# A change to a kernel

A Trainium2 kernel in raw Bass. Each change is traced through the code before it is run; then its result is given, and at the end why.

## The inputs

From the reference program:

~~~python
kernel_name = 'mk_adj_preln_d2_adj_64_d6db37'
_drawn_inputs = setup_inputs
def setup_inputs(seed: int = 0):
    np.random.seed(seed)
    _w = jnp.asarray
    def _rec_inputs():
        import jax
        import jax.numpy as jnp
        _gk = jax.random.key(seed)
        x = -0.0005207 + 1.001 * jax.random.normal(jax.random.fold_in(_gk, 1), (16, 1024, 64), jnp.float32)
        _w = (1.0 + jnp.arange(1024, dtype=jnp.float32)) ** -0.5
        _w = _w / _w.mean()
        _pij = jnp.clip(0.00390625 * _w[:, None] * _w[None, :], 0.0, 1.0)
        _a = jax.random.uniform(jax.random.fold_in(_gk, 2), (16, 1024, 1024)) < _pij
        _a = jnp.logical_or(_a, jnp.eye(1024, dtype=bool))
        _af = _a.astype(jnp.float32)
        _af = _af * jax.random.uniform(jax.random.fold_in(_gk, 3), (16, 1024, 1024), jnp.float32, 0.05, 1)
        adj = _af
        _nm = jnp.ones((16, 1024), dtype=bool)
        nodemask = _nm
        return x, adj, nodemask
    x, adj, nodemask = _rec_inputs()
    def _L0_gnn_setup():
        import jax, jax.numpy as jnp
        import numpy as np
        key = jax.random.key(seed)
        k1, k2 = jax.random.split(key)
        B, N, D = (8, 4096, 64)
        x = jax.random.normal(k1, (B, N, D), dtype=jnp.float32)
        A = jax.random.uniform(k2, (B, N, N), dtype=jnp.float32)
        return {'x': x, 'A': A}
    _L0_gnn_all = _L0_gnn_setup()
    _L0_gnn_in = {k: v for k, v in _L0_gnn_all.items() if k in ()}
    del _L0_gnn_all
    def _L1_gnn_setup():
        import jax, jax.numpy as jnp
        import numpy as np
        B, N, C, H = (8, 512, 64, 128)
        T, K = (10, 2)
        TAUS = (0.25, 0.5, 0.75)
        WTS = (0.25, 0.5, 0.25)
        EPS_GIN = 0.0
        AVG_DEG = 32.0
        key = jax.random.key(seed)
        ks = jax.random.split(key, 6)
        x = jax.random.normal(ks[0], (B, N, C), jnp.float32)
        u = jax.random.uniform(ks[1], (B, N, N))
        a = u < AVG_DEG / N
        adj = jnp.maximum(a, jnp.swapaxes(a, 1, 2)).astype(jnp.float32)
        mask = jax.random.bernoulli(ks[2], 0.9, (B, N))
        W1 = jax.random.normal(ks[3], (C, H), jnp.float32) / np.float32(np.sqrt(C))
        b1 = jnp.zeros((H,), jnp.float32)
        W2 = jax.random.normal(ks[4], (H, C), jnp.float32) / np.float32(np.sqrt(H))
        b2 = jnp.zeros((C,), jnp.float32)
        return {'x': x, 'adj': adj, 'mask': mask, 'W1': W1, 'b1': b1, 'W2': W2, 'b2': b2}
    _L1_gnn_all = _L1_gnn_setup()
    _L1_gnn_in = {k: v for k, v in _L1_gnn_all.items() if k in ('W1', 'b1', 'W2', 'b2', )}
    del _L1_gnn_all
    return {
        "x": x,
        "adj": adj,
        "nodemask": nodemask,
        "L1_gnn_W1": _L1_gnn_in["W1"],
        "L1_gnn_b1": _L1_gnn_in["b1"],
        "L1_gnn_W2": _L1_gnn_in["W2"],
        "L1_gnn_b2": _L1_gnn_in["b2"],
    }
def setup_inputs(seed=0):
    import zlib
    import numpy as np
    out = dict(_drawn_inputs(seed))
    spreads = {'L1_gnn_b1': (0.0, 0.1), 'L1_gnn_b2': (0.0, 0.1)}
    factors = {}
    for name, (base, spread) in spreads.items():
        noise = np.random.default_rng([zlib.crc32(name.encode()), seed]).standard_normal(out[name].shape)
        drawn = base * np.exp(spread * noise) if base else spread * noise
        out[name] = jnp.asarray(drawn.astype(out[name].dtype))
    for name, factor in factors.items():
        out[name] = (out[name] * factor).astype(out[name].dtype)
    return out
~~~

## The kernel

This version passes the check below. Parts that the changes do not touch are left out, as marked.

~~~python
from contextlib import ExitStack
import concourse.bass as bass
from concourse import mybir
ALU = mybir.AluOpType
ACT = mybir.ActivationFunctionType
F32 = mybir.dt.float32
F16 = mybir.dt.float16
I32 = mybir.dt.int32
AX = mybir.AxisListType.X
B, N, C, H = 16, 1024, 64, 128
P = 128
T = N // P
NP = B // 2
# ... lines 14 to 33 stand in the diff
class Token:
    def __init__(self, lane):
        self.lane, self.used, self.value = lane, False, None
class DmaToken:
    def __init__(self, sem, value):
        self.sem, self.value, self.used = sem, value, True
class Lane:
    def __init__(self, sem):
        self.sem, self.ops = sem, []
    def do(self, fn, *waits):
        t = Token(self)
        for w in waits:
            if w is not None:
                w.used = True
        self.ops.append((fn, [w for w in waits if w is not None], t))
        return t
    def count(self):
        n = 0
        for _, _, t in self.ops:
# ... lines 53 to 55 left out
    def issue(self, eng):
        seen = {}
        for fn, waits, t in self.ops:
            for w in waits:
                sem = w.sem if isinstance(w, DmaToken) else w.lane.sem
                if seen.get(id(sem), 0) < w.value:
# ... lines 62 to 81 left out
def program(nc, x_d, adj_d, mask_d, w1_d, b1_d, w2_d, b2_d, cf_d, ch_d, out_d):
    with ExitStack() as ctx:
        def sb(name, shape, dt=F32):
            return ctx.enter_context(nc.sbuf_tensor(name, shape, dt))
        def sem(name):
            return ctx.enter_context(nc.semaphore(name))
        banks = {k: ctx.enter_context(nc.psum_tensor("ps" + k, [P, 512], F32))
                 for k in ("T0", "T1", "L", "S0", "S1", "G0", "G1", "M")}
        X = sb("X", [P, 2, 2, T, C])
        H0A = sb("H0A", [P, 2 * T, C + 1])
        XC = sb("XC", [P, 2 * T, C])
        H1 = sb("H1", [P, T, 2, C])
        HL = sb("HL", [P, 2, 2, T, C], F16)
        NADJ = 4
        ADJ = sb("ADJ", [P, NADJ, N])
        ADJT = sb("ADJT", [P, 2, 4, P])
        OHB = sb("OHB", [P, 16384], F16)
# ... lines 99 to 115 stand in the diff
        W1 = sb("W1", [P, H])
        W2 = sb("W2", [P, C])
        B1 = sb("B1", [P, 1])
        B2 = sb("B2", [1, C])
        MU8 = sb("MU8", [P, P], mybir.dt.uint8)
        MKF = SL[:, 0, 0:128]
        MK = sb("MK", [P, B * T])
# ... lines 123 to 128 stand in the diff
        s_adj = [sem(f"s_adj{i}") for i in range(NADJ)]
        s_x = [sem(f"s_x{i}") for i in range(2)]
        s_out = [sem(f"s_out{i}") for i in range(2)]
        s_c = sem("s_c")
        f_p, f_d, f_l = sem("f_p"), sem("f_d"), sem("f_l")
        idf = CF[:, CF_ID:CF_ID + P]
        def dma(dst, src, sm, value, *waits):
            SP.do(lambda e: Done(e.dma_start(dst, src).then_inc(sm, 16)), *waits)
# ... lines 137 to 141 left out
        def const(dst, src):
            nonlocal n_c
            n_c += 16
            return dma(dst, src, s_c, n_c)
        const(CF[:, :], cf_d)
        const(CH[:, :, :], ch_d)
        const(W1[0:C, :], w1_d)
        const(W1[C:P, :], w1_d)
        const(W2[:, :], w2_d)
        const(B1[:, :], b1_d.rearrange("(h o) -> h o", o=1))
# ... lines 152 to 158 stand in the diff
        free = {k: None for k in banks}
        free["M"] = t_mk
        adj_n, adj_free = 0, [None] * NADJ
        at_free = [None, None]
        st = {"T": 0, "S": 0, "G": 0, "AT": 0}
        def ring(kind):
            k = f"{kind}{st[kind] % 2}"
            st[kind] += 1
# ... lines 167 to 173 stand in the diff
            sums, mean, var, sd, rs = (ST[:, i, :] for i in range(5))
            bc = lambda v: v.unsqueeze(2).to_broadcast([P, 2 * T, C])
            sq = H0A[:, :, 0:C] if tag == 0 else H1[:, :, :, :].rearrange("p t b c -> p (t b) c")
            a = DV.do(lambda e: e.tensor_reduce(sums, src, AX, ALU.add), *waits)
            a = DV.do(lambda e: e.tensor_scalar(mean, sums, 1.0 / C, None, ALU.mult), a)
            a = DV.do(lambda e: e.tensor_tensor(XC[:, :, :], src, bc(mean), ALU.subtract), a)
            a = DV.do(lambda e: e.tensor_tensor(sq, XC[:, :, :], XC[:, :, :], ALU.mult), a)
            a = DV.do(lambda e: e.tensor_reduce(var, sq, AX, ALU.add), a)
            a = AC.do(lambda e: e.activation(sd, var, ACT.Sqrt, bias=CF[:, CF_EPS:CF_EPS + 1],
                                             scale=1.0 / C), a, c_all)
            a = DV.do(lambda e: e.reciprocal(rs, sd), a)
            for i, o in enumerate(outs):
                r = ST[:, 4, T * i:T * i + T].unsqueeze(2).to_broadcast([P, T, C])
                xc = XC[:, T * i:T * i + T, :]
                last = DV.do(lambda e, o=o, r=r, xc=xc: e.scalar_tensor_tensor(
                    out=o, in0=xc, scalar=0.0, in1=r, op0=ALU.max, op1=ALU.mult), a)
            return last
        def load_x(g):
            sl = g % 2
            t = None
            for i in range(2):
                t = dma(X[:, sl, i], x_d[2 * g + i].rearrange("(t p) c -> p t c", p=P), s_x[sl],
                        32 * (g // 2) + 16 * (i + 1), x_free[sl])
            x_ready[g] = t
        def prepare(g):
            nonlocal adj_n
            sl = g % 2
            if g == 0:
                load_x(0)
            xs = X[:, sl].rearrange("p b t c -> p (b t) c")
            t_h0 = layernorm_relu(xs, [H0A[:, T * i:T * i + T, 0:C] for i in range(2)],
                                  [x_ready[g], t_one, tok.get("h0_read"), tok.get("xc_read")], 0)
            yield
            for b in range(2):
                t_cum = []
                t_nei = []
                for t in range(T):
                    bt = 2 * g + b
                    k = adj_n % NADJ
                    adj_n += 1
                    got = dma(ADJ[:, k, :], adj_d[bt, t * P:t * P + P, :], s_adj[k],
                              16 * ((adj_n - 1) // NADJ + 1), *(adj_free[k] or ()))
# ... lines 216 to 225 stand in the diff
                        tok.get("oh_read") if b == 0 else tok.get("nei_read"))
                    t_cum.append(d3)
                    for hf in range(2):
                        bk = ring("T")
                        for j in range(4):
                            c0 = (4 * hf + j) * P
                            tp = PE.do(lambda e, bk=bk, j=j, a=a, c0=c0: e.transpose(
                                banks[bk][:, j * P:j * P + P], a[:, c0:c0 + P], idf),
                                got, c_all, free[bk] if j == 0 else None)
                        i2 = st["AT"] % 2
                        st["AT"] += 1
                        ev = AC.do(lambda e, bk=bk, i2=i2: e.activation(
                            ADJT[:, i2], banks[bk][:, :].rearrange("p (k n) -> p k n", n=P), ACT.Copy),
                            tp, at_free[i2])
                        free[bk] = ev
                        for j in range(4):
                            kt = 4 * hf + j
                            mm = PE.do(lambda e, i2=i2, j=j, kt=kt, b=b, t=t: e.matmul(
                                banks["L"][:, 65 * (t % 4):65 * (t % 4) + 65], ADJT[:, i2, j, :],
# ... lines 245 to 298 left out
                nd = POS[:, b]
                for k in range(T):
                    for ch in range(2):
                        bk = ring("S")
                        def score(e, bk=bk, k=k, ch=ch):
                            o = banks[bk]
                            for j in range(4):
# ... lines 306 to 312 left out
                                if t == k:
                                    e.matmul(oj, CH[:, CH_ID, :], CH[:, CH_ID, :], start=False,
                                             stop=False, skip_group_check=True)
                            return e.matmul(o[:, :], CH[:, CH_NEG, :],
                                            CUM[:, k * N + 512 * ch:k * N + 512 * ch + 512],
                                            start=False, stop=True, skip_group_check=True)
                        w = PE.do(score, t_rem, t_nei[-1], free[bk])
                        ndc = nd[:, k, 512 * ch:512 * ch + 512]
                        free[bk] = AC.do(lambda e, ndc=ndc, bk=bk: e.activation(ndc, banks[bk][:, :],
                                                                              ACT.Relu), w,
                                         tok.get("pos_read"))
                    if k % 4 == 3:
                        yield
                tok["nei_read"] = w
                t_nd = free[bk]
                for ch in range(2):
                    bk = ring("S")
                    cs = slice(512 * ch, 512 * ch + 512)
                    def total(e, bk=bk, cs=cs, nd=nd):
                        for k in range(T):
                            m = e.matmul(banks[bk][:, :], CH[:, CH_ONE, :], nd[:, k, cs],
# ... lines 334 to 348 stand in the diff
                            bias=CF[:, CF_BIASQ + q:CF_BIASQ + q + 1]), w, tok.get("rq_read"))
                    free[bk] = r
                    for q in range(3):
# ... lines 352 to 363 stand in the diff
                        bk = ring("S")
                        cs = slice(512 * ch, 512 * ch + 512)
                        def place(e, bk=bk, k=k, cs=cs, nd=nd):
                            for j in range(k + 1):
                                m = e.matmul(banks[bk][:, :], CH[:, CH_PRE if j == k else CH_ONE, :],
                                             nd[:, j, cs], start=(j == 0), stop=(j == k))
                            return m
                        w = PE.do(place, t_nd, free[bk])
                        free[bk] = AC.do(lambda e, k=k, cs=cs, bk=bk, nd=nd: e.activation(
                            nd[:, k, cs], banks[bk][:, :], ACT.Copy), w)
# ... lines 374 to 383 stand in the diff
            yield
            for i in range(2):
                h1, hi, lo = H1[:, :, i, :], HL[:, 0, i], HL[:, 1, i]
                w = AC.do(lambda e, h1=h1, hi=hi: e.activation(hi, h1, ACT.Copy, scale=HSCALE), t_h1,
                          tok.get("oh_read"))
# ... lines 389 to 411 stand in the diff
            io = SL[:, 6:8, :].rearrange("p a n -> p (a n)")[:, 0:N]
            u = SL[:, 8:10, :].rearrange("p a n -> p (a n)")[:, 0:N]
            u2 = SL[:, 10:12, :].rearrange("p a n -> p (a n)")[:, 0:N]
            def on_pe(e):
                flag = e.value_load(any_ap)
                with e.If(flag):
                    with e.Fori(0, N // 2) as i:
                        f = e.value_load(fl_ap[:, bass.ds(i, 1)])
                        with e.If(f):
                            for _ in range(2):
                                e.wait_ge(f_d, 1)
                                e.sem_clear(f_d)
                                for k in range(T):
                                    gb = (g0, g1)[k // 4]
                                    for b in range(2):
                                        mm = e.matmul(gb[C * b:C * b + C, (k % 4) * P:(k % 4) * P + P],
                                                      COL[:, b, k, :].to_broadcast([P, C]),
                                                      CH[:, CH_ID, :], start=(k % 4 == 0),
                                                      stop=(k % 4 == 3), skip_group_check=True)
                                mm.then_inc(f_p, 1)
                return e.nop()
            def on_dve(e):
                def link(ins):
                    ins.then_inc(f_l, 1)
                    e.wait_ge(f_l, 1)
# ... lines 437 to 442 stand in the diff
                        f = e.value_load(fl_ap[:, bass.ds(i, 1)])
                        with e.If(f):
                            for odd in range(2):
                                for b in range(2):
                                    link(e.tensor_copy(COL[:, b], POS[:, b, :, bass.ds(i * 2 + odd, 1)]))
                                e.sem_inc(f_d, 1)
                                e.wait_ge(f_p, 1)
                                e.sem_clear(f_p)
# ... lines 451 to 456 stand in the diff
                                    c3 = cur.rearrange("q (n o) -> q n o", o=1)
                                    n3 = nxt.rearrange("q (n o) -> q n o", o=1)
                                    a0, a1, ar = stage_views(c3, p, k)
                                    b0, b1, br = stage_views(n3, p, k)
                                    link(e.tensor_tensor(b0, a0, a1, ALU.min))
                                    link(e.tensor_tensor(b1, a0, a1, ALU.max))
                                    if ar is not None:
# ... lines 464 to 473 stand in the diff
                                    link(e.tensor_tensor(u, u, u2, ALU.min))
                                    link(e.tensor_scalar(u, u, 1.0, 0.0, ALU.add, ALU.max))
                                    link(e.scalar_tensor_tensor(out=wt, in0=u, scalar=WTS[q], in1=wt,
                                                                op0=ALU.mult, op1=ALU.add))
                                link(e.tensor_tensor(nxt, cur, wt, ALU.mult))
# ... lines 479 to 494 stand in the diff
            pass
        def gather(ci, lane0, w, d0, nd, my):
            n0 = CLASSES[ci][0] + lane0
            c = Chunk()
            c.cols = w * nd
# ... lines 500 to 506 stand in the diff
                    .rearrange("p (k c) -> p k c", k=T)
                ps = POS[:, b, :, n0:n0 + w]
                waits = (tok["pos", b], oh_free[r], tok["nei_read"])
                if ci == 0:
                    for k4 in range(2):
                        ov = oh[:, 4 * k4:4 * k4 + 4, :].rearrange("p k (d n) -> p k d n", n=w)
                        pv = ps[:, 4 * k4:4 * k4 + 4, :].unsqueeze(2).to_broadcast([P, 4, nd, w])
                        iv = CH[:, CH_IOTA, d0:d0 + nd].unsqueeze(1).unsqueeze(3)\
                            .to_broadcast([P, 4, nd, w])
                        for kk in range(4):
                            t = DV.do(lambda e, ov=ov, pv=pv, iv=iv, kk=kk: e.tensor_tensor(
                                ov[:, kk], pv[:, kk], iv[:, kk], ALU.is_equal), *waits, c_all)
                else:
                    for j in range(nd):
                        t = DV.do(lambda e, oh=oh, ps=ps, j=j, d=d0 + j, w=w: e.tensor_scalar(
                            oh[:, :, j * w:j * w + w], ps, float(N + 1 + d), None, ALU.is_equal), *waits)
                ohs.append(oh)
            def mms(e):
                for k in range(T):
                    for part in range(2):
                        for b in range(2):
                            m = e.matmul(banks[bk][C * b:C * b + C, 0:c.cols], HL[:, part, b, k, :],
                                         ohs[b][:, k, :], start=(k == 0 and part == 0),
                                         stop=(k == T - 1 and part == 1), skip_group_check=True)
                return m
            c.mm = PE.do(mms, t, tok["hl"], free[bk])
            oh_free[r] = c.mm
# ... lines 534 to 598 stand in the diff
            w = n1 - n0
# ... lines 600 to 606 stand in the diff
                free[bk] = t
# ... lines 608 to 629 stand in the diff
                layer = t
            my["sorted", 3] = (loc, layer)
            my["spare"] = [a for a, _ in spare]
        def weigh_last(my):
# ... lines 634 to 651 stand in the diff
                        t = DV.do(lambda e, zc=zc, n=n, lane0=lane0: e.tensor_tensor(
                            zc, banks["M"][:, n - 256 - lane0:n - lane0], H1T[:, n:n + 256], ALU.add), s_)
                    free["M"] = t
                    yield
            my["z1"] = t
        def finish(g, my):
# ... lines 658 to 664 stand in the diff
            tok["red_read"] = t
            any_ap = ANY[0:1, g:g + 1].bitcast(I32)
            def patch(e):
                def link(ins):
                    ins.then_inc(f_l, 1)
                    e.wait_ge(f_l, 1)
                    e.sem_clear(f_l)
                flag = e.value_load(any_ap)
# ... lines 673 to 687 stand in the diff
            for b in range(2):
                bm = "M"
                for ch in range(2):
                    bk = ring("S")
                    w = PE.do(lambda e, b=b, ch=ch, bk=bk: e.matmul(
                        banks[bk][:, :], W1[C * b:C * b + C, :], z[ch][C * b:C * b + C, :], start=True,
                        stop=True), t_z, free[bk])
                    a = AC.do(lambda e, bk=bk, ch=ch: e.activation(hid[ch], banks[bk][:, :], ACT.Relu,
                                                                  bias=B1[:, 0:1]), w, hr[ch], t_z)
                    free[bk] = a
                    def second(e, ch=ch, bm=bm):
                        for j in range(4):
                            o = banks[bm][:, (4 * ch + j) * C:(4 * ch + j) * C + C]
                            e.matmul(o, hid[ch][:, j * P:j * P + P], W2[:, :], start=(ch == 0 and j == 0),
                                     stop=False, skip_group_check=True)
                            m = e.matmul(o, CF[0:1, CF_ONE:CF_ONE + P], B2[0:1, :], start=False,
                                         stop=(ch == 1 and j == 3), skip_group_check=True)
                        return m
                    y = PE.do(second, a, free[bm])
                    hr[ch] = y
                mk = MK[:, (2 * g + b) * T:(2 * g + b) * T + T].unsqueeze(2).to_broadcast([P, T, C])
                tv = tmp.rearrange("p (t c) -> p t c", c=C)
                t = DV.do(lambda e, tv=tv, mk=mk, bm=bm: e.tensor_tensor(
                    tv, banks[bm][:, :].rearrange("p (t c) -> p t c", c=C), mk, ALU.mult), y,
                    tok.get("tmp_read"), t_z)
                free[bm] = t
                xv = X[:, sl, b]
                t = PO.do(lambda e, tv=tv, xv=xv: e.tensor_tensor(xv, xv, tv, ALU.add), t)
                tok["tmp_read"] = t
                out_n[sl] += 16
# ... lines 718 to 772 stand in the diff
        @block.tensor
        def _(e):
            PE.issue(e)
        @block.scalar
        def _(e):
            AC.issue(e)
        @block.vector
        def _(e):
            DV.issue(e)
        @block.gpsimd
        def _(e):
            PO.issue(e)
        @block.sync
        def _(e):
# ... lines 787 to 789 left out
def constants():
# ... lines 791 to 798 left out
    for i, (_, _, slots) in enumerate(CLASSES):
        cf[:, CF_CAP + i] = -slots
    cf[:, CF_ONE:CF_ONE + P] = 1.0
    ch = np.zeros((P, 7, P), np.float16)
# ... lines 803 to 810 left out
def kernel(x, adj, nodemask, L1_gnn_W1, L1_gnn_b1, L1_gnn_W2, L1_gnn_b2):
# ... lines 812 to 815 left out
    cf, ch = constants()
# ... lines 817 to 820 left out
    arrays, args = {}, []
    for name, a in given.items():
        a = np.ascontiguousarray(a)
        arrays[f"in_{name}"] = a
        args.append(nc.dram_tensor(f"in_{name}", a.shape, mybir.dt.from_np(a.dtype),
# ... lines 826 to 830 left out
~~~

## The check

Each version is built for the chip and then run in the instruction-level simulator with its race detector on. The run must end, and the outputs must be finite and agree with the reference within bounds. A version can fail by a data race, a semaphore race, a deadlock, NaN or inf, wrong values, a read of memory that it has not written, or a refusal by the build. The simulator fills memory that was never written with NaN and refuses most reads of bytes that still belong to an earlier tile.

## Change 1, to the kernel above

~~~diff
--- before.py
+++ after.py
@@ -14,20 +14,19 @@
 TAUS = (0.25, 0.5, 0.75)
 WTS = (0.25, 0.5, 0.25)
 HSCALE = 4096.0
-PAD = 65536.0
 BIG = 1.0e9
 NOMATCH = 9999.0
-CLASSES = [(0, 8, 128), (8, 80, 32), (80, 256, 16), (256, 1024, 12)]
-NET12 = [
-    [(0, 8), (1, 7), (2, 6), (3, 11), (4, 10), (5, 9)],
-    [(0, 1), (2, 5), (3, 4), (6, 9), (7, 8), (10, 11)],
-    [(0, 2), (1, 6), (5, 10), (9, 11)],
-    [(0, 3), (1, 2), (4, 6), (5, 7), (8, 11), (9, 10)],
-    [(1, 4), (3, 5), (6, 8), (7, 10)],
-    [(1, 3), (2, 5), (6, 9), (8, 10)],
-    [(2, 3), (4, 5), (6, 7), (8, 9)],
-    [(4, 6), (5, 7)],
-    [(3, 4), (5, 6), (7, 8)],
+PREP = 33
+CLASSES = [(0, 8, 128), (8, 80, 32), (80, 256, 16), (256, 1024, 11)]
+NET11 = [
+    [(0, 9), (1, 6), (2, 4), (3, 7), (5, 8)],
+    [(0, 1), (3, 5), (4, 10), (6, 9), (7, 8)],
+    [(1, 3), (2, 5), (4, 7), (8, 10)],
+    [(0, 4), (1, 2), (3, 7), (5, 9), (6, 8)],
+    [(0, 1), (2, 6), (4, 5), (7, 8), (9, 10)],
+    [(2, 4), (3, 6), (5, 7), (8, 9)],
+    [(1, 2), (3, 4), (5, 6), (7, 8)],
+    [(2, 3), (4, 5), (6, 7)],
 ]
 CF_ID, CF_BIASQ, CF_WQ, CF_EPS, CF_CAP, CF_ONE, CF_N = 0, 128, 131, 134, 135, 139, 267
 (CH_ID, CH_NEG, CH_PRE, CH_ONE, CH_OFF, CH_IOTA, CH_SEL) = range(7)
@@ -99,17 +98,18 @@
         NEI = OHB[:, 0:8192]
         CUM = OHB[:, 8192:16384]
         POS = sb("POS", [P, 2, T, N], F16)
-        NSL = 16
+        NSL = 15
         SL = sb("SL", [P, NSL, 768])
         SA = sb("SA", [P, 16 * 176])
         SB = sb("SB", [P, 16 * 176])
         RED = sb("RED", [P, 256])
-        NVN = sb("NVN", [P, N])
-        COEF = sb("COEF", [P, 2, N], F16)
+        SZ = sb("SZ", [P, 1024])
+        COEF = sb("COEF", [P, 2, 2, N], F16)
         RQ = sb("RQ", [P, 3, 512], F16)
         H1T = sb("H1T", [P, N])
         ZF = sb("ZF", [P, N])
-        FL = sb("FL", [1, 2, N], F16)
+        FL = sb("FL", [1, N], F16)
+        FLO = sb("FLO", [1, 512], F16)
         ANY = sb("ANY", [1, NP])
         CF = sb("CF", [P, CF_N])
         CH = sb("CH", [P, 7, P], F16)
@@ -123,6 +123,7 @@
         ST = sb("ST", [P, 6, 2 * T])
         SK = sb("SK", [P, 8, T])
         FB = sb("FB", [P, 4])
+        MARK = sb("MARK", [P, 1])
         COL = sb("COL", [P, 2, T, 1], F16)
         s = {k: sem("s_" + k) for k in ("pe", "act", "dve", "pool", "sp")}
         PE, AC, DV, PO, SP = (Lane(s[k]) for k in ("pe", "act", "dve", "pool", "sp"))
@@ -152,7 +153,6 @@
         const(B2[:, :], b2_d.rearrange("(o c) -> o c", o=1))
         c_all = const(MU8[:, :], mask_d.rearrange("b (t p) -> (b t) p", p=P))
         t_one = DV.do(lambda e: e.memset(H0A[:, :, C:C + 1], 1.0))
-        t_zf = DV.do(lambda e: e.memset(ZF[:, :], 0.0))
         t = DV.do(lambda e: e.tensor_copy(MKF, MU8[:, :]), c_all)
         t = PE.do(lambda e: e.transpose(banks["M"][:, 0:P], MKF, idf), t, c_all)
         t_mk = DV.do(lambda e: e.tensor_copy(MK[:, :], banks["M"][:, 0:P]), t)
@@ -167,7 +167,6 @@
             return k
         tok = {}
         oh_free = [None, None]
-        pending = {}
         x_ready, x_free = {}, {0: None, 1: None}
         out_n = [0, 0]
         def layernorm_relu(src, outs, waits, tag):
@@ -216,10 +215,11 @@
                     a = ADJ[:, k, :]
                     nei = NEI[:, t * N:t * N + N]
                     nd0 = nei[:, t * P:t * P + P]
-                    d = DV.do(lambda e, nei=nei, a=a: e.tensor_scalar(nei, a, 0.0, None, ALU.is_gt),
-                              got, tok.get("oh_read") if b == 0 else tok.get("nei_read"))
-                    d2 = DV.do(lambda e, nd0=nd0: e.tensor_tensor(nd0, nd0, CH[:, CH_OFF, :], ALU.mult),
-                               d, c_all)
+                    d = AC.do(lambda e, nei=nei, a=a: e.activation(nei, a, ACT.Sign), got,
+                              tok.get("oh_read") if b == 0 else tok.get("nei_read"))
+                    d2 = AC.do(lambda e, nei=nei: e.activation(nei, nei, ACT.Relu), d)
+                    d2 = PO.do(lambda e, nd0=nd0: e.tensor_tensor(nd0, nd0, CH[:, CH_OFF, :], ALU.mult),
+                               d2, c_all)
                     t_nei.append(d2)
                     d3 = DV.do(lambda e, t=t, nei=nei: e.tensor_tensor_scan(
                         CUM[:, t * N:t * N + N], nei, nei, 0.0, ALU.add, ALU.max), d2,
@@ -334,15 +334,17 @@
                                          start=(k == 0), stop=(k == T - 1))
                         return m
                     w = PE.do(total, t_nd, free[bk])
-                    hs = slice(C * b, C * b + C)
-                    AC.do(lambda e, bk=bk, cs=cs, hs=hs: e.activation(
-                        NVN[hs, cs], banks[bk][hs, :], ACT.Copy, scale=-PAD), w, tok.get("nvn_read"))
+                    fl = FL[0:1, cs] if b == 0 else FLO[0:1, :]
                     for i, (n0, n1, d) in enumerate(CLASSES):
-                        lo, hi = max(n0, 512 * ch), min(n1, 512 * ch + 512)
+                        lo, hi = max(n0 - 512 * ch, 0), min(n1 - 512 * ch, 512)
                         if lo < hi:
-                            AC.do(lambda e, bk=bk, lo=lo, hi=hi, i=i, ch=ch, b=b: e.activation(
-                                FL[0:1, b, lo:hi], banks[bk][0:1, lo - 512 * ch:hi - 512 * ch], ACT.Relu,
-                                bias=CF[0:1, CF_CAP + i:CF_CAP + i + 1]), w, tok.get("fl_read"))
+                            f = AC.do(lambda e, bk=bk, lo=lo, hi=hi, i=i, fl=fl: e.activation(
+                                fl[:, lo:hi], banks[bk][0:1, lo:hi], ACT.Relu,
+                                bias=CF[0:1, CF_CAP + i:CF_CAP + i + 1]), w, *tok.get("fl_read", ()))
+                    if b == 1:
+                        f = PO.do(lambda e, cs=cs: e.tensor_tensor(FL[0:1, cs], FL[0:1, cs], FLO[0:1, :],
+                                                                   ALU.add), f)
+                        tok["fl_read"] = (f,)
                     for q in range(3):
                         r = AC.do(lambda e, bk=bk, q=q: e.activation(
                             RQ[:, q, :], banks[bk][:, :], ACT.Abs, scale=TAUS[q],
@@ -352,12 +354,12 @@
                         r = AC.do(lambda e, q=q: e.activation(
                             RQ[:, q, :], RQ[:, q, :], ACT.Relu, scale=-WTS[q],
                             bias=CF[:, CF_WQ + q:CF_WQ + q + 1]), free[bk])
-                    co = COEF[:, b, cs]
+                    co = COEF[:, sl, b, cs]
                     r = PO.do(lambda e, co=co: e.tensor_tensor(co, RQ[:, 0, :], RQ[:, 1, :], ALU.add), r,
-                              tok.get("coef_read"))
+                              tok.get(("coef_read", sl)))
                     r = PO.do(lambda e, co=co: e.tensor_tensor(co, co, RQ[:, 2, :], ALU.add), r)
                     tok["rq_read"] = r
-                    tok["coef", b] = r
+                    tok["coef", sl, b] = r
                 yield
                 for k in reversed(range(T)):
                     for ch in range(2):
@@ -374,10 +376,7 @@
                     if k % 4 == 0:
                         yield
                 tok["pos", b] = free[bk]
-            w = PO.do(lambda e: e.tensor_tensor(FL[:, 0, :], FL[:, 0, :], FL[:, 1, :], ALU.add),
-                      tok["pos", 1])
-            tok["any"] = DV.do(lambda e, g=g: e.tensor_reduce(ANY[0:1, g:g + 1], FL[:, 0, :], AX, ALU.add),
-                               w)
+            tok["any"] = DV.do(lambda e, g=g: e.tensor_reduce(ANY[0:1, g:g + 1], FL[:, :], AX, ALU.add), f)
             xs = X[:, sl].rearrange("p b t c -> p (b t) c")
             t_h1 = layernorm_relu(xs, [H1[:, :, i, :] for i in range(2)], [t_x1, tok.get("h1_read")], 1)
             tok["xc_read"] = t_h1
@@ -389,23 +388,25 @@
                 w = DV.do(lambda e, h1=h1, hi=hi, lo=lo: e.scalar_tensor_tensor(
                     out=lo, in0=h1, scalar=HSCALE, in1=hi, op0=ALU.mult, op1=ALU.subtract), w)
             tok["hl"] = w
+            if g + 1 < NP:
+                load_x(g + 1)
+            tok["h1"] = t_h1
+            yield
+        def turn(g):
             for hf in range(2):
                 bk = ring("T")
                 for j in range(4):
                     h1 = H1[:, 4 * hf + j].rearrange("p b c -> p (b c)")
                     tp = PE.do(lambda e, bk=bk, j=j, h1=h1: e.transpose(
-                        banks[bk][:, j * P:j * P + P], h1, idf), t_h1, free[bk] if j == 0 else None)
+                        banks[bk][:, j * P:j * P + P], h1, idf), tok["h1"], free[bk] if j == 0 else None)
                 free[bk] = AC.do(lambda e, bk=bk, hf=hf: e.activation(
                     H1T[:, 512 * hf:512 * hf + 512], banks[bk][:, :], ACT.Copy), tp, tok.get("h1t_read"))
             tok["h1_read"] = tp
             tok["h1t"] = free[bk]
-            if g + 1 < NP:
-                load_x(g + 1)
-            yield
         def overflow(g, my):
             g0, g1 = banks["G0"], banks["G1"]
             any_ap = ANY[0:1, g:g + 1].bitcast(I32)
-            fl_ap = FL[0:1, 0, :].bitcast(I32)
+            fl_ap = FL[0:1, :].bitcast(I32)
             va, vb = SL[:, 0:2, :].rearrange("p a n -> p (a n)")[:, 0:N], \
                 SL[:, 2:4, :].rearrange("p a n -> p (a n)")[:, 0:N]
             wt = SL[:, 4:6, :].rearrange("p a n -> p (a n)")[:, 0:N]
@@ -437,6 +438,7 @@
                     e.sem_clear(f_l)
                 flag = e.value_load(any_ap)
                 with e.If(flag):
+                    link(e.memset(ZF[:, :], -BIG))
                     link(e.memset(u, 1.0))
                     link(e.tensor_tensor_scan(io, u, u, 0.0, ALU.add, ALU.max))
                     with e.Fori(0, N // 2) as i:
@@ -451,6 +453,10 @@
                                 for j, gb in enumerate((g0, g1)):
                                     link(e.tensor_scalar(va[:, 512 * j:512 * j + 512], gb[:, :], 1024.5,
                                                          BIG, ALU.is_lt, ALU.mult))
+                                link(e.tensor_scalar(u, va, 0.5 * BIG, None, ALU.is_gt))
+                                link(e.tensor_reduce(FB[:, 3:4], u, AX, ALU.add))
+                                link(e.tensor_scalar(FB[:, 0:1], FB[:, 3:4], -1.0, float(N), ALU.mult,
+                                                     ALU.add))
                                 link(e.tensor_tensor(va, va, H1T[:, :], ALU.max))
                                 cur, nxt = va, vb
                                 for p, k in merge_stages(N):
@@ -464,10 +470,9 @@
                                         link(e.tensor_copy(br, ar))
                                     cur, nxt = nxt, cur
                                 nv = FB[:, 0:1]
-                                link(e.tensor_copy(nv, NVN[:, bass.ds(i * 2 + odd, 1)]))
                                 link(e.memset(wt, 0.0))
                                 for q in range(3):
-                                    link(e.tensor_scalar(FB[:, 1:2], nv, -TAUS[q] / PAD, 1.0 - TAUS[q],
+                                    link(e.tensor_scalar(FB[:, 1:2], nv, TAUS[q], 1.0 - TAUS[q],
                                                          ALU.mult, ALU.add))
                                     link(e.tensor_scalar(u, io, FB[:, 1:2], None, ALU.subtract))
                                     link(e.tensor_scalar(u2, u, -1.0, None, ALU.mult))
@@ -479,16 +484,16 @@
                                 link(e.tensor_reduce(FB[:, 2:3], nxt, AX, ALU.add))
                                 link(e.tensor_tensor(ZF[:, bass.ds(i * 2 + odd, 1)], FB[:, 2:3],
                                                      H1T[:, bass.ds(i * 2 + odd, 1)], ALU.add))
-                return e.nop()
-            my["any_pe"] = PE.do(on_pe, tok["any"], tok["pos", 0], tok["pos", 1], free["G0"], free["G1"],
+                return e.memset(MARK[:, :], 0.0)
+            PE.do(on_pe, tok["any"], tok["pos", 0], tok["pos", 1], free["G0"], free["G1"],
                                  c_all)
-            my["zf"] = DV.do(on_dve, tok["any"], tok["h1t"], t_zf, my["any_pe_wait"], tok.get("sl_read"),
-                             *tok.get("last_dve", ()))
+            my["zf"] = DV.do(on_dve, tok["any"], tok["h1t"], tok.get("mark"), *tok.get("sl_read", ()))
+            tok["mark"] = my["zf"]
         def chunks_of(ci):
             n0, n1, d = CLASSES[ci]
             w = n1 - n0
             if ci == 3:
-                return [(0, 512, j, 1) for j in range(d)] + [(512, 256, j, 2) for j in range(0, d, 2)]
+                return [(0, 512, j, 1) for j in range(d)] + [(512, 256, j, min(2, d - j)) for j in range(0, d, 2)]
             per = 512 // w
             return [(0, w, j, min(per, d - j)) for j in range(0, d, per)]
         class Chunk:
@@ -500,7 +505,6 @@
             r = st["OH"] = (st.get("OH", -1) + 1) % 2
             c.bk = ring("G")
             bk = c.bk
-            take_up(bk)
             ohs = []
             for b in range(2):
                 oh = OHB[:, (2 * r + b) * 4096:(2 * r + b) * 4096 + T * c.cols]\
@@ -534,65 +538,55 @@
             tok["oh_last"] = c.mm
             c.args = (ci, lane0, w, d0, nd)
             return c
-        def evacuate(c, slot, *waits):
-            ci, lane0, w, d0, nd = c.args
-            n0 = CLASSES[ci][0] + lane0
-            for j in range(nd):
-                t = DV.do(lambda e, j=j, w=w, n0=n0, d=d0 + j, bk=c.bk: e.scalar_tensor_tensor(
-                    out=slot(d)[:, lane0:lane0 + w], in0=NVN[:, n0:n0 + w], scalar=PAD * (d + 1),
-                    in1=banks[bk][:, j * w:j * w + w], op0=ALU.add, op1=ALU.max), c.mm, *waits)
-            free[c.bk] = t
-            return t
-        def take_up(bk):
-            if bk in pending:
-                pending.pop(bk)()
-        def gather_all(ci, slot, my, *waits):
+        def gather_all(ci, put, my, *waits):
             for a in chunks_of(ci):
                 c = gather(ci, *a, my)
-                def up(c=c):
-                    my["ev", ci] = evacuate(c, slot, *waits)
-                take_up("G1" if c.bk == "G0" else "G0")
-                pending[c.bk] = up
+                for dst, src in put(c.cols, *a):
+                    t = AC.do(lambda e, dst=dst, src=src, bk=c.bk: e.activation(
+                        dst, banks[bk][:, src], ACT.Copy), c.mm, *waits)
+                free[c.bk] = t
                 yield
-            take_up(c.bk)
+            my["ev", ci] = t
         def batcher(ci, my):
             n0, n1, d = CLASSES[ci]
             w = n1 - n0
-            cur, nxt = (v[:, 0:d * w].rearrange("p (d n) -> p d n", n=w) for v in (SA, SB))
+            cur, nxt = (v[:, 0:d * w].rearrange("p (d n) -> p d n", n=w) for v in (SZ if ci == 0 else SA, SB))
             t = my["ev", ci]
             for p, k in merge_stages(d):
                 a0, a1, ar = stage_views(cur, p, k)
                 b0, b1, br = stage_views(nxt, p, k)
                 wb = (t, tok.get("sb_read"))
-                t = DV.do(lambda e, b0=b0, a0=a0, a1=a1: e.tensor_tensor(b0, a0, a1, ALU.min), *wb)
-                t = DV.do(lambda e, b1=b1, a0=a0, a1=a1: e.tensor_tensor(b1, a0, a1, ALU.max), *wb)
+                t = DV.do(lambda e, b0=b0, a0=a0, a1=a1: e.tensor_tensor(b0, a0, a1, ALU.max), *wb)
+                t = DV.do(lambda e, b1=b1, a0=a0, a1=a1: e.tensor_tensor(b1, a0, a1, ALU.min), *wb)
                 if ar is not None:
                     t = DV.do(lambda e, br=br, ar=ar: e.tensor_copy(br, ar), *wb)
                 cur, nxt = nxt, cur
                 yield
+            tok["sb_read"] = t
             my["sorted", ci] = (cur, t)
-        def coef_rows(ci, lane0, w, d0, nd):
+        def coef_rows(my, ci, lane0, w, d0, nd):
             n0 = CLASSES[ci][0] + lane0
             bk = ring("G")
-            take_up(bk)
+            co = COEF[:, my["sl"]]
             def mms(e):
-                for b in range(2):
-                    o = banks[bk][C * b:C * b + C, 0:w * nd]
-                    if ci == 0:
-                        ov = o.rearrange("p (d n) -> p d n", n=w)
-                        for n in range(w):
-                            m = e.matmul(ov[:, :, n], COEF[:, b, n0 + n:n0 + n + 1].to_broadcast([P, C]),
+                oo = [banks[bk][C * b:C * b + C, 0:w * nd] for b in range(2)]
+                if ci == 0:
+                    ov = [o.rearrange("p (d n) -> p d n", n=w) for o in oo]
+                    for n in range(w):
+                        for b in range(2):
+                            m = e.matmul(ov[b][:, :, n], co[:, b, n0 + n:n0 + n + 1].to_broadcast([P, C]),
                                          CH[:, CH_SEL, d0:d0 + nd], start=(n == 0), stop=(n == w - 1),
                                          skip_group_check=True)
-                    else:
-                        for j in range(nd):
-                            m = e.matmul(o[:, j * w:j * w + w],
+                else:
+                    for j in range(nd):
+                        for b in range(2):
+                            m = e.matmul(oo[b][:, j * w:j * w + w],
                                          CH[:, CH_SEL, d0 + j:d0 + j + 1].to_broadcast([P, C]),
-                                         COEF[:, b, n0:n0 + w], start=(j == 0), stop=(j == nd - 1),
+                                         co[:, b, n0:n0 + w], start=(j == 0), stop=(j == nd - 1),
                                          skip_group_check=True)
                 return m
-            t = PE.do(mms, tok["coef", 0], tok["coef", 1], free[bk], c_all)
-            tok["coef_last"] = t
+            t = PE.do(mms, tok["coef", my["sl"], 0], tok["coef", my["sl"], 1], free[bk], c_all)
+            tok["coef_read", my["sl"]] = t
             return bk, t
         def weigh(ci, my):
             n0, n1, d = CLASSES[ci]
@@ -600,7 +594,7 @@
             cur, t = my["sorted", ci]
             flat = cur.rearrange("p d n -> p (d n)")
             for lane0, w_, d0, nd in chunks_of(ci):
-                bk, mm = coef_rows(ci, lane0, w_, d0, nd)
+                bk, mm = coef_rows(my, ci, lane0, w_, d0, nd)
                 v = flat[:, d0 * w:(d0 + nd) * w]
                 t = DV.do(lambda e, v=v, bk=bk, n=nd * w: e.tensor_tensor(v, v, banks[bk][:, 0:n], ALU.mult),
                           t, mm)
@@ -608,22 +602,23 @@
                 yield
             r = DV.do(lambda e: e.tensor_reduce(RED[:, n0:n1], cur.rearrange("p d n -> p n d"), AX, ALU.add),
                       t, tok.get("red_read"))
-            tok["sb_read"] = r
+            if ci == 1:
+                tok["sb_read"] = r
             my["red", ci] = r
             yield
         def network(my):
-            loc = list(range(12))
-            spare = [(i, None) for i in range(12, NSL)]
+            loc = list(range(11))
+            spare = [(i, None) for i in range(11, NSL)]
             layer = my["ev", 3]
-            for level in NET12:
+            for level in NET11:
                 t = None
                 for i, j in level:
                     (la, lb) = loc[i], loc[j]
                     (s1, r1), (s2, r2) = spare.pop(0), spare.pop(0)
                     DV.do(lambda e, la=la, lb=lb, s1=s1: e.tensor_tensor(SL[:, s1, :], SL[:, la, :],
-                                                                        SL[:, lb, :], ALU.min), layer, r1)
+                                                                        SL[:, lb, :], ALU.max), layer, r1)
                     t = DV.do(lambda e, la=la, lb=lb, s2=s2: e.tensor_tensor(SL[:, s2, :], SL[:, la, :],
-                                                                            SL[:, lb, :], ALU.max), layer, r2)
+                                                                            SL[:, lb, :], ALU.min), layer, r2)
                     loc[i], loc[j] = s1, s2
                     spare += [(la, t), (lb, t)]
                     yield
@@ -634,18 +629,18 @@
             loc, t = my["sorted", 3]
             done = {}
             for lane0, w, d0, nd in chunks_of(3):
-                bk, mm = coef_rows(3, lane0, w, d0, nd)
+                bk, mm = coef_rows(my, 3, lane0, w, d0, nd)
                 for j in range(nd):
                     v = SL[:, loc[d0 + j], lane0:lane0 + w]
                     t = DV.do(lambda e, v=v, bk=bk, j=j, w=w: e.tensor_tensor(
                         v, v, banks[bk][:, j * w:j * w + w], ALU.mult), my["sorted", 3][1], mm)
                     d = d0 + j
                     s_ = PE.do(lambda e, v=v, d=d, w=w: e.matmul(
-                        banks["M"][:, 0:w], idf, v, start=(d == 0), stop=(d == 11)), t,
+                        banks["M"][:, 0:w], idf, v, start=(d == 0), stop=(d == 10)), t,
                         free["M"] if d == 0 else None)
                 free[bk] = t
                 yield
-                if d0 + nd == 12:
+                if d0 + nd == 11:
                     z = my["z"]
                     for n in range(256 + lane0, 256 + lane0 + w, 256):
                         zc = z[n // 512][:, n % 512:n % 512 + 256]
@@ -658,7 +653,7 @@
             sl = g % 2
             sp = my["spare"]
             z = my["z"]
-            hid = [SL[:, sp[2], 0:512], SB[:, 0:512]]
+            hid = [SL[:, sp[2], 0:512], SZ[:, 0:512]]
             tmp = SL[:, sp[3], 0:512]
             t = DV.do(lambda e: e.tensor_tensor(z[0][:, 0:256], RED[:, :], H1T[:, 0:256], ALU.add),
                       my["red", 0], my["red", 1], my["red", 2], my["sorted", 3][1])
@@ -673,15 +668,12 @@
                 with e.If(flag):
                     for ch in range(2):
                         mask = tmp.bitcast(I32)
-                        for n0, n1, d in CLASSES:
-                            lo, hi = max(n0, 512 * ch), min(n1, 512 * ch + 512)
-                            if lo < hi:
-                                link(e.tensor_scalar(mask[:, lo - 512 * ch:hi - 512 * ch], NVN[:, lo:hi],
-                                                     -PAD * (d + 0.5), None, ALU.is_lt))
-                        link(e.copy_predicated(z[ch], mask, ZF[:, 512 * ch:512 * ch + 512]))
-                return e.nop()
-            t = DV.do(patch, t, my["z1"])
-            tok["h1t_read"] = tok["nvn_read"] = tok["fl_read"] = t
+                        zf = ZF[:, 512 * ch:512 * ch + 512]
+                        link(e.tensor_scalar(mask, zf, -0.5 * BIG, None, ALU.is_gt))
+                        link(e.copy_predicated(z[ch], mask, zf))
+                return e.memset(MARK[:, :], 0.0)
+            t = tok["mark"] = DV.do(patch, t, my["z1"], tok["mark"])
+            tok["h1t_read"] = t
             t_z = t
             yield
             hr = [None, None]
@@ -718,55 +710,58 @@
                 x_free[sl] = dma(out_d[2 * g + b].rearrange("(t p) c -> p t c", p=P), xv, s_out[sl],
                                  out_n[sl], t)
                 yield
-            tok["sl_read"] = t
-            my["done"] = t
-            tok["sb_free"] = y
-        def along(main, side):
-            main, side = list(main), side
-            for _ in main:
+            tok["sl_read"] = (t, y)
+        def together(*gens):
+            total = max(n for n, _ in gens)
+            done = [0] * len(gens)
+            for i in range(total):
+                for j, (n, gen) in enumerate(gens):
+                    while done[j] * total < (i + 1) * n:
+                        next(gen, None)
+                        done[j] += 1
+            for _, gen in gens:
+                for _ in gen:
+                    pass
+        def chain(*gens):
+            for gen in gens:
+                yield from gen
+        together((1, prepare(0)))
+        turn(0)
+        for g in range(NP):
+            my = {"sl": g % 2}
+            overflow(g, my)
+            def put(buf):
+                def places(cols, lane0, w, d0, nd):
+                    yield buf[:, d0 * w:d0 * w + cols], slice(0, cols)
+                return places
+            def put_last(cols, lane0, w, d0, nd):
+                for j in range(nd):
+                    yield SL[:, d0 + j, lane0:lane0 + w], slice(j * w, j * w + w)
+            later = tok.get("sl_read", ())
+            c3 = gather_all(3, put_last, my, my["zf"], *later)
+            for _ in chain(gather_all(0, put(SZ), my, *later),
+                           gather_all(1, put(SA), my, tok.get("sa_read"))):
                 pass
-        def run(gen, *others):
-            for _ in gen:
+            together((17, c3), (52, chain(batcher(0, my), batcher(1, my), weigh(0, my), weigh(1, my))))
+            for _ in gather_all(2, put(SA), my, my["sorted", 1][1]):
                 pass
-        for _ in prepare(0):
-            pass
-        for g in range(NP):
-            my = {"any_pe_wait": None}
-            overflow(g, my)
-            slot_a = {}
-            for ci in range(3):
-                n0, n1, d = CLASSES[ci]
-                v = SA[:, 0:d * (n1 - n0)].rearrange("p (d n) -> p d n", n=n1 - n0)
-                slot_a[ci] = lambda d_, v=v: v[:, d_, :]
-            c3 = gather_all(3, lambda d_: SL[:, d_, :], my, my["zf"], tok.get("sl_read"))
-            def some(gen, n):
-                for _ in range(n):
-                    next(gen, None)
-            run(gather_all(0, slot_a[0], my, my["zf"], tok.get("sb_read")))
-            some(c3, 4)
-            run(batcher(0, my))
-            run(weigh(0, my))
-            run(gather_all(1, slot_a[1], my, tok.get("sb_read")))
-            some(c3, 4)
-            run(batcher(1, my))
-            run(weigh(1, my))
-            run(c3)
-            run(gather_all(2, slot_a[2], my, my["red", 0], my["sorted", 1][1]))
+            tok["fl_read"] = (my["zf"], tok["oh_last"])
             tok["oh_read"] = tok["oh_last"]
             tok["pos_read"] = tok["oh_last"]
-            nxt = prepare(g + 1) if g + 1 < NP else iter(())
-            keep = dict(tok)
             def tail():
                 yield from batcher(2, my)
                 yield from weigh(2, my)
+                tok["sa_read"] = my["red", 2]
                 yield from network(my)
                 sp = my["spare"]
                 my["z"] = [SL[:, sp[0], 0:512], SL[:, sp[1], 0:512]]
                 yield from weigh_last(my)
                 yield from finish(g, my)
-            run(tail())
-            tok["coef_read"] = tok["coef_last"]
-            run(nxt)
+            if g + 1 < NP:
+                together((76, tail()), (PREP, prepare(g + 1)))
+                turn(g + 1)
+            else:
+                together((1, tail()))
         for lane in (PE, AC, DV, PO, SP):
             lane.count()
         block = ctx.enter_context(nc.Block())
~~~

### Trace

**Step 1. The diff, hunk by hunk.**
- Constants: PAD goes, PREP = 33 arrives, class 3 drops from 12 to 11 slots, NET11 replaces NET12.
- Buffers: NSL 15, NVN gone, SZ new, COEF doubled by group parity, FL one row, FLO and MARK new.
- Setup: the ZF memset and `pending` go.
- prepare: NEI by AC Sign and Relu, then a PO multiply; FL/FLO sums on PO; `tok["coef", sl, b]`; `load_x(g + 1)` stays in prepare; H1 transposes move to `turn`.
- overflow: ZF memset to -BIG, count in FB[:, 3:4], MARK memset as the final instruction.
- gather_all: AC copies out of PSUM; `take_up` gone.
- batcher, network: max first, descending; SZ for class 0.
- weigh_last, finish: 11 slots, hid[1] in SZ, patch mask from ZF.
- Main loop: `together` interleaves tail(g) with prepare(g+1).

**Step 2. Space.** NSL saves 3072 bytes per partition, NVN 4096, FL 2048. SZ adds 4096, COEF 4096, FLO 1024, MARK a few bytes. The sum shrinks slightly.

**Step 3. Is descending order without padding the same sum?** A missing neighbour now gathers 0. H1 comes from `op0=ALU.max` with 0.0, so values are nonnegative and zeros sort last, at ranks past the count. Rank d from the top has ascending rank n-1-d; TAUS and WTS are symmetric about 0.5, so the coefficient set is unchanged.

**Step 4. NEI.** Does PO see finished AC data? `d2` on AC waits for `d`, PO waits for AC, and the scan waits for PO. For b = 1 AC waits for `nei_read`, the last score matmul, which reads CUM and so follows the scans. For b = 0 it waits for `oh_read`. The matmuls wait for `t_nei[-1]`; a PO count that high includes the earlier PO instructions. The line that sets `adj_free` is left out.

**Step 5. FL.** AC writes FL (b = 0) and FLO (b = 1); PO adds after `f`; the second FLO write waits for `tok["fl_read"] = (f,)`. The any-reduction waits for the last PO add. The next group waits for `(my["zf"], tok["oh_last"])`, which covers the DVE and PE loads of FL. The order holds.

**Step 6. G banks after overflow.** Could a gather matmul overwrite G0 while the overflow code on DVE reads it? `c.mm = PE.do(mms, t, ...)` waits for a DVE one-hot that follows `on_dve` on the strict-FIFO DVE queue. No overlap.

**Step 7. SZ, SA, SB.** Class 0 has 28 stages, so it ends in SZ; class 1 has 15, so it ends in SB; class 2 has 10, so it ends in SA. SZ holds 128·8 = 1024. Class 2 copies into SA wait for `my["sorted", 1][1]`, and its batcher waits for `sb_read` = red 1. The hidden layer in SZ is released by `sl_read = (t, y)`, passed as `later`. Spare slots of SL remain four, 11 to 14.

**Step 8. Class 3 chunks.** There are 11 chunks of width 512 and six of width 256, the last with nd = 1; `d0 + nd == 11` is met once per lane range, and `stop=(d == 10)` matches. M is reused after `free["M"] = t`.

**Step 9. S ring under interleaving.** `t_nd = free[bk]` now follows a yield, during which finish may replace free[bk]. The replacement is a later AC token, and ScalarE is strict FIFO, so it still covers the POS writes.

**Step 10. X under interleaving.** prepare(g+1) contains `load_x(g + 2)`, which fills X[:, g % 2] and waits only for `x_free[sl]` as it stands at that moment. finish(g) reads and writes that same X in `e.tensor_tensor(xv, xv, tv, ALU.add)` and sets `x_free[sl]` afterwards. Which is emitted first?

Tail yields: batcher 10, weigh 8 + 1, network 5+5+4+5+5+4+4+3 = 35, weigh_last 17 + 2, finish 1 + 2. The sum is 76, agreeing with `(76, tail())`. The constants 17 and 52 (28 + 15 + 3 + 6) are likewise exact yield counts.

**Step 11. The loop of `together`.** total = 76. At trip i, tail gets its call i+1. prepare gets a call while `done * 76 < (i + 1) * 33`. On the first trip, 0 < 33 gives call 1. At i = 37, 16·76 = 1216 < 1254 gives call 17. Call 33 needs 32·76 = 2432 < (i+1)·33, first true at i = 73 (2442). By then tail has made 74 calls and stands at the yield after `t_z = t`; both residual blocks, calls 75 and 76, are still to come.

load_x sits just before prepare's last yield. If prepare has 33 yields, it runs on call 33. With g = 0, `load_x(2)` then sees x_free[0] = None: a DMA into X[:, 0] with no wait. The PO addition into X[:, 0, b] and the output DMA are emitted later, and no wait orders the load against them.

**Step 12. Does prepare have 33 yields?** Printed: one after the first layernorm; per b two in scoring, one after the coefficients, two in placement; then two at the end: 13. The left-out lines must add 10 per b for 33. They are not printed; with 35 or more, the final drain would run tail first and close the gap. The other three counts being exact makes 33 the natural reading, and fewer yields would only make the load earlier.

**Step 13. Could another wait save it?** The load stands on SP behind the adjacency loads, which wait for `adj_free` of prepare's own work, not for finish. Program order on SP places it before finish's stores. The Trainium skill's DMA page says ordering comes from the completion semaphore, and here no wait ties the load to the PO addition.

**Step 14. Weighing.** The other new accesses close on printed lines. The load of X for group g+2 against group g's residual addition is an open pair; given 33 yields it is met in the first interleaved round, as unordered accesses before any comparison of values. The uncertainty lies in the unprinted yields. The forecast is a data race on X.

Verdict before the run: it fails with a data race (chance of passing: 36 in 100).

### Result

The version failed with a data race.

~~~text
RaceCondition: Single-core race (core 0)
READ(X) without proper synchronization with prior op WRITE(X) that updates s_x0 to 48, but this READ only waited on s_x0 >= 32. The prior op is SDMA packets on HWDGE queue of SP (qSPDynamicHW) engines 0,1,2,3,4,5,6,7,8,9,10,11,12,13,14,15 (#44 on engine 0).
Prior Instruction I-38129 :  SP DMACopy out=[dt.float32@X_set:[[2048, 128], [64, 8], [1, 64]]] in=[dt.float32@in_x_set+262144:[[64, 128], [8192, 8], [1, 64]]] queue=qSPDynamicHW mode=Copy oob_is_err=True cce_op=AluOpType.bypass single_packet=False ant_dge_precooked=True  update:S[s_x0]+=16
Current Instruction I-37318 :  PL TensorTensor wait:S[s_dve]>=262 out=[dt.float32@X_set:[[2048, 128], [1, 512]]] in=[dt.float32@X_set:[[2048, 128], [1, 512]], dt.float32@SL_set+4608:[[11520, 128], [1, 512]]] op=AluOpType.add  update:S[s_pool]++1
~~~

## Trying a fix

Steps 10 and 11 found this. The update of s_x0 to 48 is the first transfer of `load_x(2)`, 32 + 16; the Pool read belongs to group 0's residual addition. The repair must emit the load after `finish(0)` sets `x_free[0]`; `turn` runs there.

~~~diff
--- before.py
+++ after.py
@@ -389,6 +389,4 @@
                     out=lo, in0=h1, scalar=HSCALE, in1=hi, op0=ALU.mult, op1=ALU.subtract), w)
             tok["hl"] = w
-            if g + 1 < NP:
-                load_x(g + 1)
             tok["h1"] = t_h1
             yield
@@ -404,4 +402,6 @@
             tok["h1_read"] = tp
             tok["h1t"] = free[bk]
+            if g + 1 < NP:
+                load_x(g + 1)
         def overflow(g, my):
             g0, g1 = banks["G0"], banks["G1"]
~~~

`turn(g + 1)` follows the drained tail of group g, so its load takes the token of that group's last output DMA, and still precedes `prepare(g + 2)`, which reads `x_ready`. `turn(0)` loads the untouched second half of X. Every wait still names an earlier operation, no buffer grows, and yield counts stay. The remaining risk is a fault the race hid: buffer reuse in later groups, or the values of the descending sort. Chance of passing: 80 in 100.

The patched version passed the check.

The run confirms that the race on X is gone and that the later groups, which the failing run never finished, meet the check; the patched version was not run on a chip. The patch cures the fault. The load of group g + 2 now waits for the last output DMA of group g, which uses the same X slot. The interleaving, the eleven slots and the other parts of the change stay.

## Why change 1 failed

`load_x` takes `x_free[sl]` as it stands when it is emitted. The version before the change ran `run(tail())` before `run(nxt)`, so `finish(g)` had already set that token to its output DMA. The wait on that token protected X, and the emission order alone made it name the right DMA.

The deciding rule is in the Trainium skill's architecture page: engines synchronize only through semaphores. A chip could be harmed too (not run): the new batch can replace x before the add, and the sum can overwrite the new batch.

The trace in hindsight. The forecast of the first run was right. Step 10 decided it, with step 11 placing the load at trip 73, after 74 tail calls and before both residual adds.

- Step 2, "The sum shrinks slightly": 9216 bytes are saved and 9216 added, plus 4 for MARK, so it grows.
- Step 7, "remain four, 11 to 14": those are the starting spares. The network rotates them, and the message's `SL_set+4608` puts `tmp` in slot 6 (4608/768).
- Step 11, "At i = 37": call 17 comes at i = 36, as 1216 < 1221.
- Step 14, "close on printed lines": not all do. The reuse of ADJ, which AC now reads in place of DVE, rests on the line that sets `adj_free`, and step 4 itself says that this line is left out.

Step 12's yield count and step 13's `adj_free` rested on left-out lines. The failing run settles that the load was unprotected, not the exact count. The patched version does not depend on that count for this load, because `turn(g + 1)` runs after both generators are drained.

To carry over. When generators that emit instructions are interleaved, check each token read from shared state at emission: find whether the code that sets it for the buffer's last user has already run, by counting the yields on both sides.
